# A change to a kernel

A Trainium2 kernel in raw Bass. Each change is traced through the code before it is run; then its result is given, and at the end why.

## The inputs

The reference program's inputs, by name, type and shape:

~~~text
x: float32 [625, 512]
src: int32 [20000]
dst: int32 [20000]
edge_type_8: int32 [20000]
L0_gnn_W_self: float32 [512, 512]
L0_gnn_b_self: float32 [512]
L0_gnn_W_rel: float32 [16, 512, 512]
L0_gnn_b_rel: float32 [16, 512]
L0_ffn_router_w: float32 [8, 512]
L0_ffn_router_b: float32 [8]
L0_ffn_fc1_w: float32 [8, 2048, 512]
L0_ffn_fc1_b: float32 [8, 2048]
L0_ffn_fc2_w: float32 [8, 512, 1024]
L0_ffn_fc2_b: float32 [8, 512]
~~~

## The kernel

This version passes the check below. Parts that the changes do not touch are left out, as marked.

~~~python
from contextlib import ExitStack
import concourse.bass as bass
from concourse import mybir
F32 = mybir.dt.float32
F16 = mybir.dt.float16
I32 = mybir.dt.int32
U32 = mybir.dt.uint32
ACT = mybir.ActivationFunctionType
ALU = mybir.AluOpType
AX_X = mybir.AxisListType.X
P = 128
NODES = 625
D = 512
KD = D // P
NT = (NODES + P - 1) // P
PADDED = NT * P
LAST = NODES - (NT - 1) * P
EDGES = 20000
RELS = 8
EXPERTS = 8
HID = 1024
KH = HID // P
EP = 125
EC = EDGES // EP
EDGE_CHUNKS = (EDGES + NT * (P - 1)) // P
COLS_PER_REL = EC // RELS
COLS_PER_TILE = COLS_PER_REL // NT
RING = 20
HALF = RING // 2
SEG = 2 * COLS_PER_REL
TAIL = EDGE_CHUNKS - 4 * SEG
assert TAIL == 1 and SEG == 2 * RING
CH = 1024
REL_CHUNKS = 2
GNN_CHUNKS = REL_CHUNKS * (2 * RELS + 1)
SLOTS = 12
COUNTS = 400
RAW = 4
POOL_FIRST, POOL_CHUNKS = (8, 9, 10, 11), (2, 5, 8, 11)
DVE_CHUNKS = tuple(n for n in range(SLOTS) if n not in POOL_CHUNKS)
PASSES = (2 * NODES + EXPERTS * P) // P
BIAS2_BANKS = (2, 3, 4, 5, 7)
SX = 64.0
SW = 64.0
SH = 64.0
SA = 16.0
LN_EPS = 1e-5
def build(nc, x, src, dst, rel, gnn_w, b_self, b_rel, router_w, router_b, ffn_w, fc1_b, fc2_b, out):
    with ExitStack() as ctx:
        def sb(name, shape, dt):
            return ctx.enter_context(nc.sbuf_tensor(name, shape, dt))
        def sem(name):
            return ctx.enter_context(nc.semaphore(name))
        x_sb = sb("x_sb", [P, NT, D], F32)
        xT_hi = sb("xT_hi", [P, KD, PADDED], F16)
        xT_lo = sb("xT_lo", [P, KD, PADDED], F16)
        w_raw = sb("w_raw", [P, RAW, CH], F32)
        w_hi = sb("w_hi", [P, SLOTS, CH], F16)
        w_lo = sb("w_lo", [P, SLOTS, CH], F16)
        def self_sb(t):
            return (w_hi[:, KH + t, :] if t < 4 else w_lo[:, KH, :]).bitcast(F32)
        scratch = sb("scratch", [P, 2 * NT * 1024 + (RING + 1) * 1024 + 20 * 456 + (SEG + 1) * P], F16)
        cut = [0]
        def part(cols):
            cut[0] += cols
            return scratch[:, cut[0] - cols:cut[0]]
# ... lines 67 to 72 left out
        def edge_part(rows, dt):
            return part(2 * rows * EC).bitcast(dt).rearrange("p (n c) -> p n c", c=EC)
# ... lines 75 to 85 left out
        cut[0] = 0
        w_hi2 = part(SLOTS * CH).rearrange("p (s c) -> p s c", s=SLOTS)
        w_lo2 = part(SLOTS * CH).rearrange("p (s c) -> p s c", s=SLOTS)
        wset = ((w_hi, w_lo), (w_hi2, w_lo2))
        xr_hi = part(NT * D).rearrange("p (t n) -> p t n", t=NT)
        xr_lo = part(NT * D).rearrange("p (t n) -> p t n", t=NT)
        slot_hot = part(NT * P).rearrange("p (t n) -> p t n", t=NT)
        xg_hi = part(KD * P).rearrange("p (k n) -> p k n", k=KD)
        xg_lo = part(KD * P).rearrange("p (k n) -> p k n", k=KD)
        aT_hi = part(KH * P).rearrange("p (k n) -> p k n", k=KH)
        aT_lo = part(KH * P).rearrange("p (k n) -> p k n", k=KH)
        silu = part(2 * KH * P).bitcast(F32).rearrange("p (k n) -> p k n", k=KH)
        glu = part(2 * KH * P).bitcast(F32).rearrange("p (k n) -> p k n", k=KH)
        acc = part(2 * NT * D).bitcast(F32).rearrange("p (t n) -> p t n", t=NT)
        y_sb = part(2 * D).bitcast(F32)
# ... lines 101 to 106 left out
        count = sb("count", [P, NT, 2 * RELS], F32)
        b_self_row = w_lo[:, KH + 1, :].bitcast(F32)
        ident = sb("ident", [P, P], F32)
        zeros = sb("zeros", [P, D], F16)
# ... lines 111 to 113 left out
        before = sb("before", [P, P], F32)
# ... lines 115 to 160 left out
        y_idx = sb("y_idx", [P, 2, NT], U32)
        b1 = sb("b1", [P, EXPERTS * 2 * KH], F32)
        b1_s = sb("b1_s", [P, EXPERTS * 2 * KH], F32)
        b2 = sb("b2", [EXPERTS, D], F32)
        ps = ctx.enter_context(nc.psum_tensor("ps", [P, 8, 512], F32))
        ps_flat = ps[:, :, :].rearrange("p b n -> p (b n)")
        rows_dram = nc.dram_tensor("rows_dram", [2 * RELS * PADDED, 2 * D], F16, kind="Internal").ap()
        y_dram = nc.dram_tensor("y_dram", [(PASSES + NT - 1) * P, D], F32, kind="Internal").ap()
        rows_by_rel = rows_dram.rearrange("(r t p) c -> p r t c", p=P, t=NT)
        s_x = sem("x_loaded")
        s_xpad = sem("x_pad_zeroed")
        s_edges = sem("edges_loaded")
        s_small = sem("small_loaded")
        s_raw = [sem(f"w_raw_loaded{s}") for s in range(RAW)]
        s_const = sem("consts_ready")
        s_pool = sem("pool_chain")
        s_dve = sem("dve_chain")
        s_var = sem("var_ready")
        s_std = sem("std_ready")
        s_xn = sem("xn_ready")
        s_xT = sem("xn_transposed")
        s_xhi = sem("xT_hi_ready")
        s_xlo = sem("xT_lo_ready")
        s_whi = sem("w_hi_ready")
        s_wlo = sem("w_lo_ready")
        s_wlop = sem("w_lo_ready_by_pool")
        s_scaled = sem("w_raw_scaled_by_pool")
        s_sum = sem("part_sum_ready")
        s_pre = sem("prefix_done")
        s_bank = sem("bank_table_ready")
        s_hot = sem("sort_hot_ready")
        s_sorted = sem("column_sorted")
        s_dec = sem("list_decoded")
        s_tr = sem("transformed")
        s_brel = sem("b_rel_loaded")
        s_cnt = sem("counts_ready")
        s_cntt = sem("counts_transposed")
        s_cntc = sem("countT_copied")
        s_bsum = sem("biases_summed")
        s_rhi = sem("row_hi_ready")
        s_rlo = sem("row_lo_ready")
        s_store = [sem(f"rows_stored{q}") for q in range(2)]
        s_idx = sem("idx_copied")
        s_gat = [sem(f"gathered{s}") for s in range(RING + 1)]
        s_dhot = sem("dest_hot_ready")
# ... lines 206 to 244 left out
        def pairs(eng, expert):
            with eng.Fori(0, EXPERTS // 2 - 1) as i:
                expert(2 * i, 0, False)
                expert(2 * i + 1, 1, False)
            expert(EXPERTS - 2, 0, False)
            expert(EXPERTS - 1, 1, True)
        def plan_of(kind, e):
            _, (first, count) = nc.values_load_multi_w_load_instructions(
                plan_i[0:1, bass.ds(e, 1), :].rearrange("p e n -> p (e n)"), engines=[kind],
                min_val=0, max_val=PASSES - 1)
            return first, count
        def passes(eng, kind, e, do):
            first, count = plan_of(kind, e)
            do(e, 0, first, True)
            with eng.If(count > 1):
                with eng.Fori(1, NT) as c:
                    with eng.If(count > c):
                        do(e, c, first + c, False)
        @block.sync
        def _(sp):
            for n, a in enumerate((src, dst, rel)):
                sp.dma_start(edge_in[0:EP, n, :], a.rearrange("(p c) -> p c", c=EC)).then_inc(s_edges, 16)
            sp.dma_start(x_sb[:, 0:NT - 1, :],
# ... lines 268 to 271 left out
            def load_gnn(chunk, slot):
                sp.dma_start(w_raw[:, slot, :], gnn_w[bass.ds(chunk, 1), :, :].rearrange("a p c -> p (a c)"))\
                    .then_inc(s_raw[slot], 16)
            load_gnn(0, 0)
            load_gnn(1, 1)
# ... lines 277 to 279 left out
                sp.dma_start(y_dram[0:PASSES * P, :].rearrange("(t p) c -> p t c", p=P)[:, :, n * D // 2:(n + 1) * D // 2],
                             zeros[:, :].bitcast(F32).rearrange("p (a c) -> p a c", a=1)
                             .to_broadcast([P, PASSES, D // 2])).then_inc(s_yzero, 16)
            sp.dma_start(b_self_row[:, :], b_self.to_broadcast([P, D])).then_inc(s_small, 16)
            sp.dma_start(rw_raw[:, :], router_w).then_inc(s_small, 16)
            sp.dma_start(rb_row[:, :], router_b.to_broadcast([P, EXPERTS])).then_inc(s_small, 16)
            sp.dma_start(b1[:, :], fc1_b).then_inc(s_small, 16)
            sp.dma_start(b2[:, :], fc2_b).then_inc(s_small, 16)
            def relation(r, q):
                sp.wait_ge(s_wlo, 2 * r + 2)
                load_gnn(2 * r + 2, 2 * (1 - q))
                load_gnn(2 * r + 3, 2 * (1 - q) + 1)
                sp.wait_ge(s_rlo, NT * (r + 1))
                sp.dma_start(rows_by_rel[:, bass.ds(r, 1), :, :].rearrange("p r t c -> p (r t) c"),
                             rows_out[:, q, :, :]).then_inc(s_store[q], 16)
            with sp.Fori(0, RELS) as i:
                relation(2 * i, 0)
                relation(2 * i + 1, 1)
            def wait_split(e, n):
                pools = POOL_FIRST if isinstance(e, int) and e == 0 else POOL_CHUNKS
                if n in pools:
                    sp.wait_ge(s_wlop, len(pools) * e + (pools.index(n) + 1))
                else:
                    at = sum(m not in pools for m in range(n))
                    sp.wait_ge(s_wlo, KH * e + (GNN_CHUNKS + at + 1))
            def load_expert(e):
                for n in range(SLOTS):
                    if n >= RAW:
                        wait_split(e, n - RAW)
                    elif isinstance(e, int) and e == 0:
                        sp.wait_ge(s_wlo, GNN_CHUNKS)
                    else:
                        wait_split(e - 1, n - RAW + SLOTS)
                    sp.dma_start(w_raw[:, n % RAW, :],
                                 ffn_w[bass.ds(SLOTS * e + n, 1), :, :].rearrange("a p c -> p (a c)"))\
                        .then_inc(s_raw[n % RAW], 16)
            load_expert(0)
            load_expert(1)
            with sp.Fori(2, EXPERTS) as e:
                load_expert(e)
            for t in range(NT):
                sp.wait_ge(s_done, t + 1)
                if t < NT - 1:
                    sp.dma_start(out[t * P:(t + 1) * P, :], acc[:, t, :]).then_inc(s_out, 16)
                else:
                    sp.dma_start(out[t * P:NODES - 1, :], acc[0:LAST - 1, t, :]).then_inc(s_out, 16)
                    sp.dma_start(out[NODES - 1:NODES, :], acc[LAST - 1:LAST, t, :]).then_inc(s_out, 16)
            sp.wait_ge(s_store[0], 16 * RELS)
            sp.wait_ge(s_store[1], 16 * RELS)
            sp.wait_ge(s_out, 16 * (NT + 1))
        @block.gpsimd
        def _(pool):
            links = [0]
            def link(ins):
                links[0] += 1
                ins.then_inc(s_pool, 1)
                pool.wait_ge(s_pool, links[0])
            link(pool.memset(ident[:, :], 0.0))
            pool.affine_select(out=ident[:, :], in_=ident[:, :], compare_op=ALU.not_equal, fill=1.0, base=0,
# ... lines 339 to 350 left out
            def gather(l, slot):
                pool.indirect_dma_start(gathered[:, slot, :], None, rows_dram[0:(l + 1) * RELS * PADDED, :],
                                        bass.IndirectOffsetOnAxis(ap=ring_idx[:, slot:slot + 1], axis=0))\
                    .then_inc(s_gat[slot], 16)
            def gather_half(l, a, h, batch, summed):
                if summed is not None:
                    pool.wait_ge(s_seg, summed)
                    pool.sem_inc(s_idx, 1)
                at = l * EDGE_CHUNKS + RING * a + HALF * h
                pool.tensor_copy(ring_idx[:, HALF * h:HALF * h + HALF],
                                 row_idx[:, :, :].rearrange("p l c -> p (l c)")[:, bass.ds(at, HALF)])\
                    .then_inc(s_idx, 1)
                pool.wait_ge(s_idx, batch)
                pool.sem_inc(s_pool, 1)
                for s in range(HALF * h, HALF * h + HALF):
                    gather(l, s)
            turns = EDGE_CHUNKS // RING
            for l in range(2):
                pool.wait_ge(s_dec, l + 1)
                for q in range(2):
                    pool.wait_ge(s_store[q], 16 * (RELS // 2) * (l + 1))
                base = l * (4 * turns - 2 + 1)
                for h in range(2):
                    gather_half(l, 0, h, base + (h + 1) * (1 + l), None if l == 0 else
                                EDGE_CHUNKS - TAIL - RING + HALF * (h + 1))
                first = base + 2 * (1 + l)
                with pool.Fori(1, turns) as a:
                    for h in range(2):
                        gather_half(l, a, h, 4 * a + (first - 4 + 2 * (h + 1)),
                                    RING * a + (l * EDGE_CHUNKS - RING + HALF * (h + 1)))
                if l == 1:
                    pool.wait_ge(s_seg, EDGE_CHUNKS)
                pool.tensor_copy(ring_idx[:, RING:RING + 1],
                                 row_idx[:, l, EDGE_CHUNKS - 1:EDGE_CHUNKS]).then_inc(s_idx, 1)
                pool.wait_ge(s_idx, first + 4 * (turns - 1) + 1)
                gather(l, RING)
            def split_lo(e, n, at, parity):
                hi, lo = wset[parity]
                pool.wait_ge(s_whi, SLOTS * e + (GNN_CHUNKS + n + 1))
                pool.sem_inc(s_pool, 1)
                pool.tensor_scalar(w_raw[:, n % RAW, :], w_raw[:, n % RAW, :], SW, None, ALU.mult)\
                    .then_inc(s_scaled, 1)
                pool.wait_ge(s_scaled, len(POOL_CHUNKS) * e + (at + 1))
                pool.tensor_tensor(lo[:, n, :], w_raw[:, n % RAW, :], hi[:, n, :], ALU.subtract)\
                    .then_inc(s_wlop, 1)
            for at, n in enumerate(POOL_FIRST):
                split_lo(0, n, at, 0)
            pool.wait_ge(s_yzero, 32)
            pool.wait_ge(s_plan, 1)
            pool.sem_inc(s_yfree, 1)
            def expert(e, parity, last):
                def one(e, c, q, main):
                    for at, n in enumerate(POOL_CHUNKS if main and not last else ()):
                        split_lo(e + 1, n, at, 1 - parity)
                    pool.wait_ge(s_y, q + 2)
                    pool.sem_inc(s_pool, 1)
                    pool.dma_start(y_dram[bass.ds(q * P, P), :], y_sb).then_inc(s_yst, 16)
                    pool.wait_ge(s_yst, 16 * q + 16)
                    pool.sem_inc(s_yfree, 1)
                passes(pool, mybir.EngineType.Pool, e, one)
            pairs(pool, expert)
            pool.wait_ge(s_wlo, GNN_CHUNKS + EXPERTS * KH)
            pool.wait_ge(s_wlop, EXPERTS * len(POOL_CHUNKS))
            for t in range(NT):
                for n in range(2):
                    if t == RAW and n == 0:
                        pool.wait_ge(s_done, 1)
                    pool.indirect_dma_start(w_raw[:, t % RAW, n * D:(n + 1) * D], None, y_dram[0:PASSES * P, :],
                                            bass.IndirectOffsetOnAxis(ap=y_idx[:, n, t:t + 1], axis=0))\
                        .then_inc(s_ygat[t], 16)
        @block.scalar
        def _(act):
            def split_hi(slot, raw, loaded, to=w_hi):
                act.wait_ge(s_raw[raw], loaded)
                act.activation(to[:, slot, :], w_raw[:, raw, :], ACT.Copy, scale=SW).then_inc(s_whi, 1)
            def layer_norm_part(n):
                act.wait_ge(s_var, n + 1)
                act.activation(std[:, :], rstd[:, :], ACT.Sqrt).then_inc(s_std, 1)
                for t in range(NT):
                    act.wait_ge(s_xT, NT * n + t + 1)
                    act.activation(xT_hi[:, :, t * P:(t + 1) * P],
                                   ps[:, 5 + t % 2, :].rearrange("p (k m) -> p k m", k=KD),
                                   ACT.Copy, scale=SX).then_inc(s_xhi, 1)
                    if n == 1:
                        act.activation(xr_hi[:, t, :], xn[:, t % 2, :], ACT.Copy, scale=SX).then_inc(s_xrh, 1)
# ... lines 436 to 438 left out
            act.wait_ge(s_small, 16 * 5)
            act.activation(rw_hi[:, :], rw_raw[:, :], ACT.Copy, scale=SW).then_inc(s_rwh, 1)
            def relation(r, q, i):
                for t in range(NT):
                    if t >= NT - 2:
                        slot = 2 * (1 - q) + t - (NT - 2)
                        if t == NT - 2 and not (isinstance(r, int) and r == 0):
                            act.wait_ge(s_tr, NT * r)
                        split_hi(slot, slot, 16 * (i + 1) + 16 * q)
                    act.wait_ge(s_tr, NT * r + t + 1)
                    if t == 0 and not (isinstance(i, int) and i == 0):
                        act.wait_ge(s_store[q], 16 * i)
                    act.activation(rows_out[:, q, t, 0:D], ps[:, 5 + (q + t) % 2, :], ACT.Copy,
                                   scale=SH / (SX * SW)).then_inc(s_rhi, 1)
            relation(0, 0, 0)
            relation(1, 1, 0)
            with act.Fori(1, RELS) as i:
                relation(2 * i, 0, i)
                relation(2 * i + 1, 1, i)
            for t in range(NT):
                act.wait_ge(s_tr, 2 * RELS * NT + t + 1)
                act.activation(self_sb(t), ps[:, 5 + t % 2, :], ACT.Copy, scale=1.0 / (SX * SW))\
                    .then_inc(s_self, 1)
            def split_ffn(e, n, parity):
                used = GNN_CHUNKS // RAW + (1 if n % RAW < GNN_CHUNKS % RAW else 0)
                split_hi(n, n % RAW, 48 * e + 16 * (n // RAW + used + 1), wset[parity][0])
            for j in range(KH):
                split_ffn(0, j, 0)
            layer_norm_part(1)
            for j in range(KH, SLOTS):
                split_ffn(0, j, 0)
            act.wait_ge(s_dif, 1)
            act.activation(soft[:, 1, :], soft[:, 0, :], ACT.Exp).then_inc(s_exp, 1)
            act.wait_ge(s_plan, 1)
            act.sem_inc(s_y, 1)
            def expert(e, parity, last):
                def one(e, c, q, main):
                    split = main and not last
                    act.wait_ge(s_disp, q + 2)
                    act.activation(xg_hi[:, :, :], ps[:, 0, :].rearrange("p (k n) -> p k n", k=KD), ACT.Copy)\
                        .then_inc(s_xgh, 1)
                    for g, chunks in enumerate((range(7), range(7, 11))):
                        for n in chunks if split else ():
                            split_ffn(e + 1, n, 1 - parity)
                        act.wait_ge(s_fc1, 2 * q + g + 1)
                        act.sem_inc(s_turn, 1)
                        for j in range(4 * g, 4 * g + 4):
                            act.activation(silu[:, j, :], ps[:, 2 + 2 * g, (j % 4) * P:(j % 4 + 1) * P], ACT.Silu,
                                           bias=b1[:, bass.ds(2 * KH * e + j, 1)], scale=1.0 / (SX * SW))\
                                .then_inc(s_silu, 1)
                        act.wait_ge(s_glu, 2 * q + g + 1)
                        act.activation(aT_hi[:, 4 * g:4 * g + 4, :], glu[:, 4 * g:4 * g + 4, :], ACT.Copy,
                                       scale=SA / (SX * SW)).then_inc(s_ahi, 1)
                    if split:
                        split_ffn(e + 1, SLOTS - 1, 1 - parity)
                    act.wait_ge(s_yfree, q + 1)
                    act.wait_ge(s_fc2, q + 1)
                    act.activation(y_sb, ps[:, 6, :], ACT.Copy, scale=1.0 / (SA * SW)).then_inc(s_y, 1)
                passes(act, mybir.EngineType.Activation, e, one)
            pairs(act, expert)
        @block.vector
        def _(dve):
            links = [0]
            def link(ins):
                links[0] += 1
                ins.then_inc(s_dve, 1)
                dve.wait_ge(s_dve, links[0])
            def split_lo(slot, raw, hi_count, hi=w_hi, lo=w_lo):
                dve.wait_ge(s_whi, hi_count)
                dve.scalar_tensor_tensor(out=lo[:, slot, :], in0=w_raw[:, raw, :], scalar=SW,
                                         in1=hi[:, slot, :], op0=ALU.mult, op1=ALU.subtract)\
                    .then_inc(s_wlo, 1)
            def layer_norm_part(n):
                for t in range(NT):
# ... lines 513 to 523 left out
                def normalise(t):
                    if t >= 2:
                        dve.wait_ge(s_xT, NT * n + t - 1)
                        if n == 1:
                            dve.wait_ge(s_xrl, t - 1)
                    dve.tensor_scalar(xn[:, t % 2, :], x_sb[:, t, :], mv[:, t, 0:1], rstd[:, t:t + 1],
                                      ALU.subtract, ALU.mult).then_inc(s_xn, 1)
                def low(t):
                    dve.wait_ge(s_xhi, NT * n + t + 1)
                    dve.scalar_tensor_tensor(
                        out=xT_lo[:, :, t * P:(t + 1) * P],
                        in0=ps[:, 5 + t % 2, :].rearrange("p (k m) -> p k m", k=KD), scalar=SX,
                        in1=xT_hi[:, :, t * P:(t + 1) * P], op0=ALU.mult, op1=ALU.subtract)\
                        .then_inc(s_xlo, 1)
                    if n == 1:
                        dve.wait_ge(s_xrh, t + 1)
                        dve.scalar_tensor_tensor(out=xr_lo[:, t, :], in0=xn[:, t % 2, :], scalar=SX,
                                                 in1=xr_hi[:, t, :], op0=ALU.mult, op1=ALU.subtract)\
                            .then_inc(s_xrl, 1)
# ... lines 543 to 551 left out
            E = slice(0, EP)
# ... lines 553 to 610 left out
            def sort_hots(r, t, first):
                if not first:
                    dve.wait_ge(s_sorted, COLS_PER_REL * r + COLS_PER_TILE * (t + 1) - COLS_PER_REL)
                for u in range(COLS_PER_TILE):
                    s = COLS_PER_TILE * t + u
                    col = bass.ds(COLS_PER_REL * r + s, 1)
                    dve.tensor_scalar(sort_hot[E, s, 0:P], iota_h[E, 0:P], pos_lo[E, col], None, ALU.is_equal)
                    dve.tensor_scalar(sort_hot[E, s, P:P + 2 * EDGE_CHUNKS].bitcast(F32), iota_f[E, 0:EDGE_CHUNKS],
                                      pos_hi[E, col], packed_pair[E, col], ALU.is_equal, ALU.mult)\
                        .then_inc(s_hot, 1)
            def dest_hots(l, j, slots):
                for n, s in enumerate(slots):
                    dve.tensor_scalar(dest_hot[:, s, :], iota_h[:, 0:P], dest_f[:, l, bass.ds(j + n, 1)], None,
                                      ALU.is_equal).then_inc(s_dhot, 1)
            def relation(r, q, first, second):
                for t in range(NT):
                    if t >= NT - 2:
                        slot = 2 * (1 - q) + t - (NT - 2)
                        split_lo(slot, slot, 2 * r + 3 + t - (NT - 2))
                    sort_hots(r, t, first)
                    if second is not None:
                        s0 = COLS_PER_REL * q + COLS_PER_TILE * t
                        if second > 0:
                            dve.wait_ge(s_seg, COLS_PER_REL * r + (COLS_PER_TILE * (t + 1) - RELS * COLS_PER_REL - SEG))
                        dest_hots(0, COLS_PER_REL * r + (COLS_PER_TILE * t - RELS * COLS_PER_REL),
                                  range(s0, s0 + COLS_PER_TILE))
                    dve.wait_ge(s_rhi, NT * r + t + 1)
                    dve.scalar_tensor_tensor(out=rows_out[:, q, t, D:2 * D], in0=ps[:, 5 + (q + t) % 2, :],
                                             scalar=SH / (SX * SW), in1=rows_out[:, q, t, 0:D],
                                             op0=ALU.mult, op1=ALU.subtract).then_inc(s_rlo, 1)
            def decode(l):
                dve.wait_ge(s_sorted, EC * (l + 1))
# ... lines 643 to 673 left out
            dve.scalar_tensor_tensor(out=rw_lo[:, :], in0=rw_raw[:, :], scalar=SW, in1=rw_hi[:, :],
                                     op0=ALU.mult, op1=ALU.subtract).then_inc(s_rwl, 1)
            dve.tensor_scalar(b1_s[:, :], b1[:, :], SX * SW, None, ALU.mult)
            dve.wait_ge(s_self, NT)
# ... lines 678 to 710 left out
            for t in range(NT):
                ins = dve.max_index(top_i[:, t, :], top[:, t, :], logits[:, t, :])
            dve.tensor_tensor(soft[:, 0, :], top[:, :, 1], top[:, :, 0], ALU.subtract).then_inc(s_dif, 1)
            link(ins)
            link(dve.tensor_copy(top_if[:, :, :], top_i[:, :, :]))
# ... lines 716 to 723 left out
            for t in range(1, NT):
                link(dve.tensor_tensor(cum[:, t, :], cum[:, t - 1, :], mask[:, t, :], ALU.add))
            dve.sem_inc(s_cum, 1)
            dve.wait_ge(s_exp, 1)
            link(dve.tensor_scalar(soft[:, 0, :], soft[:, 1, :], 1.0, None, ALU.add))
            link(dve.reciprocal(soft[:, 2, :], soft[:, 0, :]))
            link(dve.tensor_tensor(soft[:, 3, :], soft[:, 1, :], soft[:, 2, :], ALU.mult))
            def by_tile(a):
                return a.rearrange("p (t a) -> p t a", a=1).to_broadcast([P, NT, EXPERTS])
            def by_expert(a):
                return a.rearrange("p (a e) -> p a e", a=1).to_broadcast([P, NT, EXPERTS])
# ... lines 735 to 743 left out
            link(dve.tensor_copy(end_f[:, :], np_i[:, :]))
            link(dve.tensor_scalar(np_f[:, :], end_f[:, :], 1.0, None, ALU.max))
            link(dve.tensor_tensor_scan(end_f[:, :], ones[:, 0:EXPERTS], np_f[:, :], 0.0, ALU.mult, ALU.add))
            dve.tensor_copy(plan_i[:, :, 1], np_f[0:1, :])
            link(dve.tensor_tensor(first_f[:, :], end_f[:, :], np_f[:, :], ALU.subtract))
            dve.tensor_copy(plan_i[:, :, 0], first_f[0:1, :])
            link(dve.tensor_tensor(pos[:, :, :], cum[:, :, :], mask[:, :, :], ALU.subtract))
            link(dve.tensor_tensor(pos[:, :, :], pos[:, :, :], by_expert(early), ALU.add))
            link(dve.scalar_tensor_tensor(out=cum[:, :, :], in0=pos[:, :, :], scalar=1.0, in1=mask[:, :, :],
# ... lines 753 to 756 left out
            link(ins)
            dve.sem_inc(s_plan, 1)
            def rows_of_tokens():
                link(dve.tensor_scalar(np_f[:, :], first_f[:, :], float(P), None, ALU.mult))
                link(dve.tensor_tensor(pos[:, :, :], pos[:, :, :], by_expert(np_f[:, :]), ALU.add))
                link(dve.tensor_tensor(hot1[:, :, :], hot1[:, :, :], pos[:, :, :], ALU.mult))
                link(dve.tensor_tensor(hot2[:, :, :], hot2[:, :, :], pos[:, :, :], ALU.mult))
                dve.tensor_reduce(y_row[:, 0, :], hot1[:, :, :], AX_X, ALU.add)
                link(dve.tensor_reduce(y_row[:, 1, :], hot2[:, :, :], AX_X, ALU.add))
                link(dve.tensor_copy(y_idx[:, :, :], y_row[:, :, :]))
            def expert(e, parity, last):
                def one(e, c, q, main):
                    split = main and not last
                    dve.wait_ge(s_disp, q + 1)
                    for t in range(NT):
                        at = NT * EXPERTS * c + NT * e + t
                        ins = dve.tensor_scalar(
                            slot_hot[:, t, :], iota_h[:, 0:P],
                            in_pass[:, :, :, :].rearrange("p c e t -> p (c e t)")[:, bass.ds(at, 1)], None,
                            ALU.is_equal)
                    ins.then_inc(s_slot, 1)
                    dve.wait_ge(s_disp, q + 2)
                    dve.tensor_copy(xg_lo[:, :, :], ps[:, 1, :].rearrange("p (k n) -> p k n", k=KD))\
                        .then_inc(s_xgl, 1)
                    for g, chunks in enumerate((DVE_CHUNKS[:5], DVE_CHUNKS[5:])):
                        for n in chunks if split else ():
                            split_next(e, n, parity)
                        for j in range(4 * g, 4 * g + 4):
                            dve.wait_ge(s_silu, KH * q + j + 1)
                            ins = dve.scalar_tensor_tensor(
                                out=glu[:, j, :], in0=ps[:, 3 + 2 * g, (j % 4) * P:(j % 4 + 1) * P],
                                scalar=b1_s[:, bass.ds(2 * KH * e + KH + j, 1)], in1=silu[:, j, :],
                                op0=ALU.add, op1=ALU.mult)
                        ins.then_inc(s_glu, 1)
                        dve.wait_ge(s_ahi, 2 * q + g + 1)
                        dve.scalar_tensor_tensor(out=aT_lo[:, 4 * g:4 * g + 4, :], in0=glu[:, 4 * g:4 * g + 4, :],
                                                 scalar=SA / (SX * SW), in1=aT_hi[:, 4 * g:4 * g + 4, :],
                                                 op0=ALU.mult, op1=ALU.subtract).then_inc(s_alo, 1)
                passes(dve, mybir.EngineType.DVE, e, one)
            def split_next(e, n, parity):
                split_lo(n, n % RAW, SLOTS * e + (GNN_CHUNKS + SLOTS + n + 1), *wset[1 - parity])
            rows_of_tokens()
            pairs(dve, expert)
            dve.wait_ge(s_cwt, 1)
            dve.tensor_copy(cwT[:, 0:4 * P], ps[0:EXPERTS, 0, :])
            dve.tensor_copy(cwT[:, 4 * P:], ps[0:EXPERTS, 1, 0:P]).then_inc(s_cwc, 1)
            for t in range(NT):
                dve.wait_ge(s_b2, t + 1)
                dve.tensor_tensor(acc[:, t, :], ps[:, BIAS2_BANKS[t], :], x_sb[:, t, :], ALU.add).then_inc(s_acc, 1)
            for t in range(NT):
                dve.wait_ge(s_acc, t + 1)
                dve.wait_ge(s_ygat[t], 32)
                for n in range(2):
                    ins = dve.scalar_tensor_tensor(out=acc[:, t, :], in0=w_raw[:, t % RAW, n * D:(n + 1) * D],
                                                   scalar=soft[:, 2 + n, t:t + 1], in1=acc[:, t, :],
                                                   op0=ALU.mult, op1=ALU.add)
                    if n == 0:
                        ins.then_inc(s_half, 1)
                        dve.wait_ge(s_half, t + 1)
                ins.then_inc(s_done, 1)
        @block.tensor
        def _(pe):
            def product(to, lhs, rhs, terms, skip=False):
                n = 0
                for k in terms:
                    (lh, ll), (rh, rl) = lhs(k), rhs(k)
                    for a, b in ((lh, rh), (lh, rl), (ll, rh)):
                        ins = pe.matmul(to, a, b, start=(n == 0), stop=(n == 3 * len(terms) - 1))
                        n += 1
                return ins
            def layer_norm_part(n):
                for t in range(NT):
                    pe.wait_ge(s_xn, NT * n + t + 1)
                    if t >= 2:
                        pe.wait_ge(s_xlo, NT * n + t - 1)
                    for k in range(KD):
                        ins = pe.transpose(ps[:, 5 + t % 2, k * P:(k + 1) * P], xn[:, t % 2, k * P:(k + 1) * P],
                                           ident[:, :])
                    ins.then_inc(s_xT, 1)
# ... lines 836 to 843 left out
            def sum_chunk(slot, hot, of, n_gathered, n_hot):
                pe.wait_ge(s_gat[slot], n_gathered)
                pe.wait_ge(s_dhot, n_hot)
                l, j, tile = of
                for part_at in range(2):
                    pe.matmul(ps_flat[:, bass.ds(tile * D, D)], dest_hot[:, hot, :],
                              gathered[:, slot, part_at * D:(part_at + 1) * D], start=False, stop=True,
                              skip_group_check=True)
                pe.matmul(ps_flat[:, bass.ds(tile * (2 * RELS) + (7 * 512 + COUNTS + RELS * l), RELS)],
                          dest_hot[:, hot, :], rel_hot[:, l, bass.ds(j, 1), :].rearrange("p a r -> p (a r)"),
                          start=False, stop=True, skip_group_check=True).then_inc(s_seg, 1)
            def tiles_of(l, j, n):
                _, tiles = nc.values_load_multi_w_load_instructions(
                    bank_i[0:1, l, bass.ds(j, n)], engines=[mybir.EngineType.PE], min_val=0, max_val=NT - 1)
                return [(l, j + u, tile) for u, tile in enumerate(tiles)]
            def relation(r, q, first, second, i=None):
                for t in range(NT):
                    if t == 0:
                        pe.wait_ge(s_wlo, 2 * r + 2)
                    if first and t < 2:
                        pe.wait_ge(s_xlo, NT)
                    else:
                        pe.wait_ge(s_rlo, NT * r + t - 1)
                    w = lambda k: 2 * q + k // 2
                    product(ps[:, 5 + (q + t) % 2, :],
                            lambda k: (xT_hi[:, k, t * P:(t + 1) * P], xT_lo[:, k, t * P:(t + 1) * P]),
                            lambda k: (w_hi[:, w(k), (k % 2) * D:(k % 2 + 1) * D],
                                       w_lo[:, w(k), (k % 2) * D:(k % 2 + 1) * D]),
                            range(KD)).then_inc(s_tr, 1)
                    for u in range(COLS_PER_TILE):
                        s = COLS_PER_TILE * t + u
                        pe.wait_ge(s_hot, COLS_PER_REL * r + s + 1)
                        pe.matmul(ps[:, 7, 0:2 * EDGE_CHUNKS], sort_hot[0:EP, s, 0:P],
                                  sort_hot[0:EP, s, P:P + 2 * EDGE_CHUNKS],
                                  start=False, stop=True, skip_group_check=True).then_inc(s_sorted, 1)
                    if second:
                        first_chunk = COLS_PER_REL * r + (COLS_PER_TILE * t - RELS * COLS_PER_REL)
                        s0 = COLS_PER_REL * q + COLS_PER_TILE * t
                        for u, of in enumerate(tiles_of(0, first_chunk, COLS_PER_TILE)):
                            sum_chunk((s0 + u) % RING, s0 + u, of,
                                      32 * i + 16 * (q - RELS + 1), first_chunk + u + 1)
            pe.matmul(ps[:, 7, :], zeros[:, 0:P], zeros[:, :], start=True, stop=True)
            relation(0, 0, True, False)
            relation(1, 1, False, False)
            with pe.Fori(1, RELS // 2) as i:
                relation(2 * i, 0, False, False)
                relation(2 * i + 1, 1, False, False)
# ... lines 891 to 895 left out
            relation(RELS + 1, 1, False, True, half)
            with pe.Fori(half + 1, RELS) as i:
                relation(2 * i, 0, False, True, i)
                relation(2 * i + 1, 1, False, True, i)
            sum_chunk(RING, SEG, tiles_of(0, EDGE_CHUNKS - 1, 1)[0], 16, EDGE_CHUNKS)
            pe.wait_ge(s_wlo, GNN_CHUNKS)
            for t in range(NT):
                if t < 2:
                    pe.wait_ge(s_rlo, 2 * RELS * NT)
                else:
                    pe.wait_ge(s_self, t - 1)
                product(ps[:, 5 + t % 2, :],
                        lambda k: (xT_hi[:, k, t * P:(t + 1) * P], xT_lo[:, k, t * P:(t + 1) * P]),
                        lambda k: (w_hi[:, k // 2, (k % 2) * D:(k % 2 + 1) * D],
                                   w_lo[:, k // 2, (k % 2) * D:(k % 2 + 1) * D]),
                        range(KD)).then_inc(s_tr, 1)
            turns = EDGE_CHUNKS // RING
            with pe.Fori(0, 4) as i:
                for g in range(0, SEG, 4):
                    for s, of in enumerate(tiles_of(1, SEG * i + g, 4), g):
                        sum_chunk(s % RING, s, of, 32 * i + 16 * (turns + s // RING + 1),
                                  SEG * i + (EDGE_CHUNKS + s + 1))
# ... lines 918 to 920 left out
            for t in range(NT):
                to = ps[0:2 * RELS, 5, t * P:(t + 1) * P] if t < 4 else ps[0:2 * RELS, 6, 0:P]
                ins = pe.transpose(to, count[:, t, :], ident[:, :])
            ins.then_inc(s_cntt, 1)
# ... lines 925 to 930 left out
            layer_norm_part(1)
            pe.wait_ge(s_xlo, 2 * NT)
            pe.wait_ge(s_rwl, 1)
            pe.wait_ge(s_dec, 2)
            for t in range(NT):
                ins = product(ps[:, 7, t * EXPERTS:(t + 1) * EXPERTS],
                              lambda k: (xT_hi[:, k, t * P:(t + 1) * P], xT_lo[:, k, t * P:(t + 1) * P]),
                              lambda k: (rw_hi[:, k * EXPERTS:(k + 1) * EXPERTS],
                                         rw_lo[:, k * EXPERTS:(k + 1) * EXPERTS]),
                              range(KD))
            ins.then_inc(s_lg, 1)
            pe.wait_ge(s_cum, 1)
            pe.matmul(ps[:, 7, 0:EXPERTS], before[:, :], cum[:, NT - 1, :], start=True, stop=True)
            pe.matmul(ps[:, 7, 16:16 + EXPERTS], ones[:, 0:P], cum[:, NT - 1, :], start=True, stop=True)\
                .then_inc(s_epre, 1)
            pe.wait_ge(s_xrl, NT)
            pe.wait_ge(s_plan, 1)
            pe.sem_inc(s_disp, 1)
            def wait_split(e, n):
                pe.wait_ge(s_wlo, KH * e + (GNN_CHUNKS + min(n + 1, KH)))
                if n >= POOL_CHUNKS[0]:
                    pe.wait_ge(s_wlop, len(POOL_CHUNKS) * e + max(sum(m <= n for m in POOL_CHUNKS),
                                                                  sum(m <= n for m in POOL_FIRST)))
            def expert(e, parity):
                wh, wl = wset[parity]
                def one(e, c, q, main):
                    pe.wait_ge(s_slot, q + 1)
                    for n, rows in enumerate((xr_hi, xr_lo)):
                        for k in range(KD):
                            for t in range(NT):
                                ins = pe.matmul(ps[:, n, k * P:(k + 1) * P], rows[:, t, k * P:(k + 1) * P],
                                                slot_hot[:, t, :], start=(t == 0), stop=(t == NT - 1))
                    ins.then_inc(s_disp, 1)
                    pe.wait_ge(s_xgh, q + 1)
                    pe.wait_ge(s_xgl, q + 1)
                    for j in range(KH):
                        if main:
                            wait_split(e, j)
                        for half_at in range(2):
                            ins = product(
                                ps[:, 2 + 2 * (j // 4) + half_at, (j % 4) * P:(j % 4 + 1) * P],
                                lambda k: tuple(w[:, j, (2 * k + half_at) * P:(2 * k + half_at + 1) * P]
                                                for w in (wh, wl)),
                                lambda k: (xg_hi[:, k, :], xg_lo[:, k, :]), range(KD))
                        if j % 4 == 3:
                            ins.then_inc(s_fc1, 1)
                    pe.wait_ge(s_y, q + 1)
                    for k in range(KH):
                        if k % 4 == 0:
                            pe.wait_ge(s_alo, 2 * q + k // 4 + 1)
                        if main and k % 2 == 0:
                            wait_split(e, KH + k // 2)
                        w_h, w_l = (w[:, KH + k // 2, (k % 2) * D:(k % 2 + 1) * D] for w in (wh, wl))
                        for n, (a, b) in enumerate(((aT_hi, w_h), (aT_hi, w_l), (aT_lo, w_h))):
                            ins = pe.matmul(ps[:, 6, :], a[:, k, :], b, start=(k == 0 and n == 0),
                                            stop=(k == KH - 1 and n == 2))
                    ins.then_inc(s_fc2, 1)
                passes(pe, mybir.EngineType.PE, e, one)
            with pe.Fori(0, EXPERTS // 2) as i:
                expert(2 * i, 0)
                expert(2 * i + 1, 1)
            pe.wait_ge(s_cw, 1)
            for t in range(NT):
                ins = pe.transpose(ps[0:EXPERTS, t // 4, (t % 4) * P:(t % 4 + 1) * P], cw[:, t, :], ident[:, :])
            ins.then_inc(s_cwt, 1)
            pe.wait_ge(s_cwc, 1)
            for t in range(NT):
                pe.matmul(ps[:, BIAS2_BANKS[t], :], cwT[:, t * P:(t + 1) * P], b2[:, :], start=True, stop=True)\
                    .then_inc(s_b2, 1)
def kernel(x, src, dst, edge_type_8, L0_gnn_W_self, L0_gnn_b_self, L0_gnn_W_rel, L0_gnn_b_rel,
           L0_ffn_router_w, L0_ffn_router_b, L0_ffn_fc1_w, L0_ffn_fc1_b, L0_ffn_fc2_w, L0_ffn_fc2_b):
    import numpy as np
    import concourse.bacc as bacc
    from concourse.bass_utils import run_bass_kernel_spmd
    gnn = np.concatenate([np.asarray(L0_gnn_W_rel), np.asarray(L0_gnn_W_self)[None]])
    gnn = gnn.transpose(0, 2, 1).reshape(2 * RELS + 1, 2, 2, P, D).transpose(0, 1, 3, 2, 4)
    gnn = gnn.reshape(GNN_CHUNKS, P, CH)
    fc1 = np.asarray(L0_ffn_fc1_w).reshape(EXPERTS, 2, KH, P, KD, P).transpose(0, 2, 5, 4, 1, 3)
    fc1 = fc1.reshape(EXPERTS, KH, P, CH)
    fc2 = np.asarray(L0_ffn_fc2_w).transpose(0, 2, 1).reshape(EXPERTS, 4, 2, P, D).transpose(0, 1, 3, 2, 4)
    fc2 = fc2.reshape(EXPERTS, 4, P, CH)
    named = {
# ... lines 1013 to 1015 left out
        "router_b": np.asarray(L0_ffn_router_b)[None],
        "ffn_w": np.concatenate([fc1, fc2], axis=1).reshape(EXPERTS * SLOTS, P, CH),
        "fc1_b": np.asarray(L0_ffn_fc1_b).reshape(EXPERTS * 2 * KH, P).transpose(1, 0),
        "fc2_b": L0_ffn_fc2_b,
    }
    nc = bacc.Bacc("TRN2", target_bir_lowering=False, num_devices=1)
    arrays, args = {}, []
    for name, a in named.items():
        a = np.ascontiguousarray(a)
        arrays[f"in_{name}"] = a
        args.append(nc.dram_tensor(f"in_{name}", a.shape, mybir.dt.from_np(a.dtype), kind="ExternalInput").ap())
    args.append(nc.dram_tensor("out_x", (NODES, D), F32, kind="ExternalOutput").ap())
# ... lines 1028 to 1030 left out
~~~

## The check

Each version is built for the chip and then run in the instruction-level simulator with its race detector on. The run must end, and the outputs must be finite and agree with the reference within bounds. A version can fail by a data race, a semaphore race, a deadlock, NaN or inf, wrong values, a read of memory that it has not written, or a refusal by the build. The simulator fills memory that was never written with NaN and refuses most reads of bytes that still belong to an earlier tile. The race detector takes semaphore waits and drains, with what follows from them, as order. Queue order serves between TensorE's matmuls and transposes, except in the row-tile case below; on another engine it does not order a compute instruction's write after an earlier compute instruction's read, whatever the distance. It also counts as data races, when nothing orders them, two engines on one PSUM bank and 32-partition quadrant, reads included; two matmuls from different row tiles of one tiling mode into one bank and quadrant; and two Pool instructions in which different Q7 cores both read or both write the same 16 partitions, the cores being counted from each operand's start partition. A wait on an engine's compute instruction covers its earlier compute instructions. Most reads of SBUF or PSUM bytes last written under another tensor's name are refused, padding included.

## Change 1, to the kernel above

~~~diff
--- before.py
+++ after.py
@@ -36,8 +36,6 @@
 SLOTS = 12
 COUNTS = 400
 RAW = 4
-POOL_FIRST, POOL_CHUNKS = (8, 9, 10, 11), (2, 5, 8, 11)
-DVE_CHUNKS = tuple(n for n in range(SLOTS) if n not in POOL_CHUNKS)
 PASSES = (2 * NODES + EXPERTS * P) // P
 BIAS2_BANKS = (2, 3, 4, 5, 7)
 SX = 64.0
@@ -183,8 +181,6 @@
         s_xlo = sem("xT_lo_ready")
         s_whi = sem("w_hi_ready")
         s_wlo = sem("w_lo_ready")
-        s_wlop = sem("w_lo_ready_by_pool")
-        s_scaled = sem("w_raw_scaled_by_pool")
         s_sum = sem("part_sum_ready")
         s_pre = sem("prefix_done")
         s_bank = sem("bank_table_ready")
@@ -295,28 +291,12 @@
             with sp.Fori(0, RELS) as i:
                 relation(2 * i, 0)
                 relation(2 * i + 1, 1)
-            def wait_split(e, n):
-                pools = POOL_FIRST if isinstance(e, int) and e == 0 else POOL_CHUNKS
-                if n in pools:
-                    sp.wait_ge(s_wlop, len(pools) * e + (pools.index(n) + 1))
-                else:
-                    at = sum(m not in pools for m in range(n))
-                    sp.wait_ge(s_wlo, KH * e + (GNN_CHUNKS + at + 1))
-            def load_expert(e):
-                for n in range(SLOTS):
-                    if n >= RAW:
-                        wait_split(e, n - RAW)
-                    elif isinstance(e, int) and e == 0:
-                        sp.wait_ge(s_wlo, GNN_CHUNKS)
-                    else:
-                        wait_split(e - 1, n - RAW + SLOTS)
-                    sp.dma_start(w_raw[:, n % RAW, :],
-                                 ffn_w[bass.ds(SLOTS * e + n, 1), :, :].rearrange("a p c -> p (a c)"))\
-                        .then_inc(s_raw[n % RAW], 16)
-            load_expert(0)
-            load_expert(1)
-            with sp.Fori(2, EXPERTS) as e:
-                load_expert(e)
+            with sp.Fori(0, EXPERTS * SLOTS // RAW) as i:
+                for n in range(RAW):
+                    sp.wait_ge(s_wlo, GNN_CHUNKS - RAW + RAW * i + n + 1)
+                    sp.dma_start(w_raw[:, n, :],
+                                 ffn_w[bass.ds(RAW * i + n, 1), :, :].rearrange("a p c -> p (a c)"))\
+                        .then_inc(s_raw[n], 16)
             for t in range(NT):
                 sp.wait_ge(s_done, t + 1)
                 if t < NT - 1:
@@ -384,24 +364,16 @@
                                  row_idx[:, l, EDGE_CHUNKS - 1:EDGE_CHUNKS]).then_inc(s_idx, 1)
                 pool.wait_ge(s_idx, first + 4 * (turns - 1) + 1)
                 gather(l, RING)
-            def split_lo(e, n, at, parity):
-                hi, lo = wset[parity]
-                pool.wait_ge(s_whi, SLOTS * e + (GNN_CHUNKS + n + 1))
-                pool.sem_inc(s_pool, 1)
-                pool.tensor_scalar(w_raw[:, n % RAW, :], w_raw[:, n % RAW, :], SW, None, ALU.mult)\
-                    .then_inc(s_scaled, 1)
-                pool.wait_ge(s_scaled, len(POOL_CHUNKS) * e + (at + 1))
-                pool.tensor_tensor(lo[:, n, :], w_raw[:, n % RAW, :], hi[:, n, :], ALU.subtract)\
-                    .then_inc(s_wlop, 1)
-            for at, n in enumerate(POOL_FIRST):
-                split_lo(0, n, at, 0)
+            for n in range(KH, SLOTS):
+                pool.wait_ge(s_whi, GNN_CHUNKS + n + 1)
+                link(pool.tensor_scalar(w_raw[:, n % RAW, :], w_raw[:, n % RAW, :], SW, None, ALU.mult))
+                pool.tensor_tensor(w_lo[:, n, :], w_raw[:, n % RAW, :], w_hi[:, n, :], ALU.subtract)\
+                    .then_inc(s_wlo, 1)
             pool.wait_ge(s_yzero, 32)
             pool.wait_ge(s_plan, 1)
             pool.sem_inc(s_yfree, 1)
             def expert(e, parity, last):
                 def one(e, c, q, main):
-                    for at, n in enumerate(POOL_CHUNKS if main and not last else ()):
-                        split_lo(e + 1, n, at, 1 - parity)
                     pool.wait_ge(s_y, q + 2)
                     pool.sem_inc(s_pool, 1)
                     pool.dma_start(y_dram[bass.ds(q * P, P), :], y_sb).then_inc(s_yst, 16)
@@ -409,8 +381,7 @@
                     pool.sem_inc(s_yfree, 1)
                 passes(pool, mybir.EngineType.Pool, e, one)
             pairs(pool, expert)
-            pool.wait_ge(s_wlo, GNN_CHUNKS + EXPERTS * KH)
-            pool.wait_ge(s_wlop, EXPERTS * len(POOL_CHUNKS))
+            pool.wait_ge(s_wlo, GNN_CHUNKS + EXPERTS * SLOTS)
             for t in range(NT):
                 for n in range(2):
                     if t == RAW and n == 0:
@@ -778,7 +749,7 @@
                     dve.wait_ge(s_disp, q + 2)
                     dve.tensor_copy(xg_lo[:, :, :], ps[:, 1, :].rearrange("p (k n) -> p k n", k=KD))\
                         .then_inc(s_xgl, 1)
-                    for g, chunks in enumerate((DVE_CHUNKS[:5], DVE_CHUNKS[5:])):
+                    for g, chunks in enumerate((range(6), range(6, 11))):
                         for n in chunks if split else ():
                             split_next(e, n, parity)
                         for j in range(4 * g, 4 * g + 4):
@@ -792,8 +763,11 @@
                         dve.scalar_tensor_tensor(out=aT_lo[:, 4 * g:4 * g + 4, :], in0=glu[:, 4 * g:4 * g + 4, :],
                                                  scalar=SA / (SX * SW), in1=aT_hi[:, 4 * g:4 * g + 4, :],
                                                  op0=ALU.mult, op1=ALU.subtract).then_inc(s_alo, 1)
+                    if split:
+                        split_next(e, SLOTS - 1, parity)
                 passes(dve, mybir.EngineType.DVE, e, one)
             def split_next(e, n, parity):
+                dve.wait_ge(s_wlo, SLOTS * e + (GNN_CHUNKS + SLOTS + n))
                 split_lo(n, n % RAW, SLOTS * e + (GNN_CHUNKS + SLOTS + n + 1), *wset[1 - parity])
             rows_of_tokens()
             pairs(dve, expert)
@@ -946,11 +920,6 @@
             pe.wait_ge(s_xrl, NT)
             pe.wait_ge(s_plan, 1)
             pe.sem_inc(s_disp, 1)
-            def wait_split(e, n):
-                pe.wait_ge(s_wlo, KH * e + (GNN_CHUNKS + min(n + 1, KH)))
-                if n >= POOL_CHUNKS[0]:
-                    pe.wait_ge(s_wlop, len(POOL_CHUNKS) * e + max(sum(m <= n for m in POOL_CHUNKS),
-                                                                  sum(m <= n for m in POOL_FIRST)))
             def expert(e, parity):
                 wh, wl = wset[parity]
                 def one(e, c, q, main):
@@ -965,7 +934,7 @@
                     pe.wait_ge(s_xgl, q + 1)
                     for j in range(KH):
                         if main:
-                            wait_split(e, j)
+                            pe.wait_ge(s_wlo, SLOTS * e + (GNN_CHUNKS + j + 1))
                         for half_at in range(2):
                             ins = product(
                                 ps[:, 2 + 2 * (j // 4) + half_at, (j % 4) * P:(j % 4 + 1) * P],
@@ -979,7 +948,7 @@
                         if k % 4 == 0:
                             pe.wait_ge(s_alo, 2 * q + k // 4 + 1)
                         if main and k % 2 == 0:
-                            wait_split(e, KH + k // 2)
+                            pe.wait_ge(s_wlo, SLOTS * e + (GNN_CHUNKS + KH + k // 2 + 1))
                         w_h, w_l = (w[:, KH + k // 2, (k % 2) * D:(k % 2 + 1) * D] for w in (wh, wl))
                         for n, (a, b) in enumerate(((aT_hi, w_h), (aT_hi, w_l), (aT_lo, w_h))):
                             ins = pe.matmul(ps[:, 6, :], a[:, k, :], b, start=(k == 0 and n == 0),
~~~

### Trace

1. Hunks in order.
   - Constants `POOL_FIRST`, `POOL_CHUNKS` and `DVE_CHUNKS` go.
   - Semaphores `s_wlop` and `s_scaled` go.
   - SP: the expert weight loads become one loop of 24 trips by 4, waiting only on `s_wlo`.
   - Pool: `split_lo` goes. Chunks 8..11 of expert 0 are split with `link(pool.tensor_scalar(...))`, then a `tensor_tensor` that increments `s_wlo`. The Pool splits in the expert loop go, and the final wait becomes one on `s_wlo`.
   - DVE: all 12 chunks of the next expert, 6 + 5 + 1, with a new `s_wlo` wait in `split_next`.
   - PE: `wait_split` becomes `s_wlo` waits with 12 per expert.

2. Counts. `GNN_CHUNKS` = 2·17 = 34. Expert 0's chunk n should bring `s_wlo` to 34+n+1, and expert e's to 34+12e+n+1. The total is 34+96 = 130, and Pool waits for `GNN_CHUNKS + EXPERTS * SLOTS` = 130. The old final wait of 34+64 shows 8 DVE increments per expert, so expert 0's chunks 0..7 come from unprinted DVE lines. With Pool's four this makes 12, and DVE adds 12 for each of experts 1 to 7. The totals agree.

3. SP loop. Trip i, slot n loads chunk 4i+n and waits 34−4+4i+n+1.
   - First trip: chunks 0..3 wait 31..34, the last four GNN chunks. GNN chunk 30 sits in raw slot 30%4 = 2, chunk 31 in slot 3, chunk 32 in slot 0 and chunk 33 in slot 1.
   - Expert chunk 0 goes to slot 0, last used by GNN chunk 32, which is complete at 33, not at 31. Does the load overwrite slot 0 while GNN chunk 32 is still being split?

4. This is tested on the printed GNN loads. In `relation(r, q)`, SP loads chunk 2r+2 into slot `2 * (1 - q)`; for r=15, q=1 these are chunks 32 and 33 in slots 0 and 1. SP then executes `sp.wait_ge(s_rlo, NT * (r + 1))` = 80 before leaving. DVE raises `s_rlo` for r=15, t=4 after `split_lo` at t=3 and t=4 of that relation, whose hi counts are 2·15+3 = 33 and 34, so for chunks 32 and 33. A wait on a later DVE instruction covers those earlier ones. Hence `s_wlo` is already 34 when SP enters, and all four slots are free. The low thresholds do no harm.

5. Later trips. Chunk 4 waits 35, chunk 0's split, the same slot. Chunk 8 waits 39 (chunk 4), chunk 12 waits 43 (chunk 8, Pool's), and chunk 95 waits 34−4+92+3+1 = 126, where chunk 91 brings exactly 126. Each load follows the low split four chunks earlier, which itself follows Act's hi read. The slots are right if the increments arrive in chunk order.

6. Do two engines on `s_wlo` break that order?
   - From Pool to DVE: `split_next(0, 0)` waits 34+12+0 = 46, which needs all of Pool's four. For later n the wait is met by DVE's own previous increment.
   - From DVE to Pool: Pool's chunk 8 waits `s_whi` 43. Act reaches chunk 8 only after `layer_norm_part(1)`, which waits `s_var` 2 and transposes fed by DVE's `normalise`. If DVE splits chunks 0..7 ahead of its own layer norm, order follows. That placement is unprinted. Act places its chunks 0..7 in just that position, but nothing printed proves it for DVE, so no fault can be claimed there.

7. Deadlock in the expert loop. Act does chunks 0..6 of the next expert before its first silu group. Chunk 6 needs the low split of chunk 2, and DVE does 0..5 before waiting for silu. Act then does 7..10 after `aT_hi` of group 0. Chunk 10 needs low 6, and DVE reaches 6..10 after `s_ahi` of that group, which Act has already raised. Chunk 11 needs low 7. DVE's own chunk 11 comes last and waits for Act's. No cycle appears. Pool's four splits wait on Act only, so DVE's wait for 46 ends.

8. PE and overwrites. `SLOTS * e + (GNN_CHUNKS + j + 1)` and the fc2 form give chunk 8+k/2 exactly. DVE writes the other set only after `dve.wait_ge(s_disp, q + 2)`, a PE increment issued after the previous expert's matmuls; PE completes in order. Closed.

9. The Pool block. The pair is: `link(pool.tensor_scalar(w_raw..., w_raw..., SW...))` writes raw slot n%4 in place, then `pool.tensor_tensor(w_lo[:, n, :], w_raw[:, n % RAW, :], w_hi[:, n, :], ...)` reads it. Operands are SBUF only and legal on Pool. The order hangs on `link`: increment `s_pool` by 1, then `pool.wait_ge(s_pool, links[0])`. Is `links[0]` the true value of `s_pool` here?

10. `links[0]` is a Python count of `link` calls, say L after the setup. But `gather_half` executes `pool.sem_inc(s_pool, 1)` without touching `links`. Per l it runs twice outside the loop and 2·(turns−1) times within: EDGE_CHUNKS = (20000+635)//128 = 161, turns = 8, so 2+14 = 16, and 32 for both l. These all precede the new splits in Pool's queue. Before chunk 8, `s_pool` is about L+32. The four waits ask for L+1, L+2, L+3 and L+4. All are met before the `tensor_scalar` has even started.

11. Could the unprinted setup lines make `links[0]` larger by 32? They stand before `gather_half`, whose printed body has no link. A setup link asking for a value above what has been counted by then would hang at once. So `links[0]` cannot lead by 32 there, and the waits are vacuous.

12. Does anything else order the write before the read? The `s_whi` wait stands ahead of the `tensor_scalar`. The removed code had `pool.wait_ge(s_scaled, ...)`, a count raised only by that instruction; it went with the hunk. Each Q7 core reads only its own partitions here, so the stale-core warning does not bite by itself. But the Trainium skill says that completion gates what waits on an instruction's semaphore and does not hold back the next Pool instruction. The check counts only waits and drains as order outside TensorE. The write to `w_raw[:, 0, :]` by `tensor_scalar` and its read by `tensor_tensor` are therefore unordered for chunk 8, and likewise for 9, 10 and 11.

13. Weighing. The counts, slots, PE waits and loop order hold. The two-engine use of `s_wlo` rests on an unprinted DVE placement. The `link` wait is stale on every schedule, since 32 uncounted increments come before it. The forecast is a data race on `w_raw` between Pool's scale and Pool's subtract, met first at chunk 8 of expert 0. A pass would require Pool's queue order to count for a read after a write.

Verdict before the run: it fails with a data race (chance of passing: 17 in 100).

### Result

The version failed with a data race.

~~~text
RaceCondition: Single-core race (core 0)
READ(w_raw) without proper synchronization with prior op WRITE(w_raw) which is Pool instruction #373, but this READ is only synchronized with Pool instructions through #371.
Prior Instruction I-564 :  PL TensorScalarPtr wait:S[w_hi_ready]>=43 out=[dt.float32@w_raw_set:[[4096, 128], [1, 1024]]] in=[dt.float32@w_raw_set:[[4096, 128], [1, 1024]], 64] op0=AluOpType.mult reverse0=False op1=AluOpType.bypass reverse1=False apply_transpose=False is_tensor_scalar_addr=False is_scalar_tensor_tensor=False is_tensor_tensor_scan=False negate_second_output=False  update:S[pool_chain]++1
Current Instruction I-566 :  PL TensorTensor wait:S[pool_chain]>=6 out=[dt.float16@w_lo_set+8192:[[12288, 128], [1, 1024]]] in=[dt.float32@w_raw_set:[[4096, 128], [1, 1024]], dt.float16@w_hi_set+8192:[[12288, 128], [1, 1024]]] op=AluOpType.subtract  update:S[w_lo_ready]++1
~~~

## Why change 1 failed

Another version passed the same check. Against the failing version:

~~~diff
--- before.py
+++ after.py
@@ -181,6 +181,7 @@
         s_xlo = sem("xT_lo_ready")
         s_whi = sem("w_hi_ready")
         s_wlo = sem("w_lo_ready")
+        s_scaled = sem("w_raw_scaled_by_pool")
         s_sum = sem("part_sum_ready")
         s_pre = sem("prefix_done")
         s_bank = sem("bank_table_ready")
@@ -366,7 +367,9 @@
                 gather(l, RING)
             for n in range(KH, SLOTS):
                 pool.wait_ge(s_whi, GNN_CHUNKS + n + 1)
-                link(pool.tensor_scalar(w_raw[:, n % RAW, :], w_raw[:, n % RAW, :], SW, None, ALU.mult))
+                pool.tensor_scalar(w_raw[:, n % RAW, :], w_raw[:, n % RAW, :], SW, None, ALU.mult)\
+                    .then_inc(s_scaled, 1)
+                pool.wait_ge(s_scaled, n - KH + 1)
                 pool.tensor_tensor(w_lo[:, n, :], w_raw[:, n % RAW, :], w_hi[:, n, :], ALU.subtract)\
                     .then_inc(s_wlo, 1)
             pool.wait_ge(s_yzero, 32)
~~~

The new Pool loop scales a raw slot in place with `link(pool.tensor_scalar(w_raw...))` and then subtracts from it with `pool.tensor_tensor(w_lo[:, n, :], w_raw[:, n % RAW, :], ...)`. The only order between the two is the wait inside `link`, whose value is the Python count `links[0]`.

`gather_half` raises the same semaphore with `pool.sem_inc(s_pool, 1)` and does not touch `links`. It runs 16 times per `l`, 32 times in all, before this loop. So `s_pool` stands well past the value asked for. The message shows it: the subtract I-566 carries `wait:S[pool_chain]>=6`, a value already passed, so I-564's own increment is not needed to meet it. The read is therefore ordered only through Pool instruction #371, while the write is #373.

The second hunk of the repair gives the scale its own `s_scaled`, raised by nothing else, and waits for `n - KH + 1`, that is 1 to 4. Each wait then needs that very scale, which cures the race.

The rule that Pool's queue does not order the pair comes from the check and the message. For the chip the Trainium skill's GPSIMD page measures stale reads only where a different core wrote the partitions; here both operands start at partition 0, so each core reads its own. Harm on the chip is not settled.

The trace in hindsight. Steps 10 and 12 decided it: the uncounted increments make the `link` waits vacuous, and nothing else orders the scale before the subtract. The recount holds: 161 chunks, 8 turns, 2 + 14 = 16 calls per `l`, 32 in all. The message's wait for 6 fits L+1 with L = 5.

Step 6 left the placement of DVE's splits of chunks 0 to 7 open because it rests on left-out lines. The passing version keeps that shared use of `s_wlo`, so the checker does not object to it. The low thresholds of step 3 also remain there and pass.

To carry over. When a change reuses a helper that waits on a running Python count, check whether other code raises the same semaphore without advancing that count before the helper's new place; if so, its wait can be met before the instruction it should cover.
